# Setup phase of a graph-attention kernel: window features and stray test reworked, intermediates moved to idle PSUM banks, ring regions shrunk, accumulator clear split into four

A Trainium2 kernel in raw Bass, reviewed for correctness before it was run.

## The reference

~~~python
import numpy as np
import jax
import jax.numpy as jnp
def _softmax(x, axis=-1):
    return jax.nn.softmax(x, axis=axis)
def _gelu(x):
    return jax.nn.gelu(x, approximate=True)
def _silu(x):
    return jax.nn.silu(x)
def _sigmoid(x):
    return jax.nn.sigmoid(x)
def _layernorm(x, axis=-1, eps=1e-05):
    m = jnp.mean(x, axis=axis, keepdims=True)
    v = jnp.var(x, axis=axis, keepdims=True)
    return (x - m) / jnp.sqrt(v + eps)
def _scatter_add(tgt, idx, src, axis=0):
    return tgt.at[idx].add(src)
def _segment_sum(src, seg, n):
    return jax.ops.segment_sum(src, seg, n)
kernel_name = 'mk_gnn_resnorm_d1_gnn_r8_db2771'
def setup_inputs(seed: int=0):
    np.random.seed(seed)
    _w = jnp.asarray
    def _rec_inputs():
        import jax
        import jax.numpy as jnp
        _gk = jax.random.key(seed)
        x = -0.000202 + 1 * jax.random.normal(jax.random.fold_in(_gk, 1), (6250, 128), jnp.float32)
        _s = jax.random.randint(jax.random.fold_in(_gk, 2), (100000,), 0, 6250, jnp.int32)
        _d = jax.random.randint(jax.random.fold_in(_gk, 3), (100000,), 0, 6250, jnp.int32)
        _loop = jnp.arange(6250, dtype=jnp.int32)
        src = jnp.concatenate([_s, _d, _loop])
        dst = jnp.concatenate([_d, _s, _loop])
        _o = jnp.argsort(dst, stable=True)
        src = src[_o]
        dst = dst[_o]
        edge_attr_128 = -6.47781e-05 + 0.999943 * jax.random.normal(jax.random.fold_in(_gk, 11), (206250, 128), jnp.float32)
        return (x, src, dst, edge_attr_128)
    x, src, dst, edge_attr_128 = _rec_inputs()
    def _L0_gnn_setup():
        import jax, jax.numpy as jnp
        import numpy as np
        N_NODES = 6250
        N_EDGES = 200000
        DIM_H = 128
        N_HEADS = 8
        OUT_DIM = DIM_H // N_HEADS
        key = jax.random.key(seed)
        ks = jax.random.split(key, 7)
        scale = 1.0 / np.sqrt(DIM_H)
        return {'h': jax.random.normal(ks[0], (N_NODES, DIM_H), dtype=jnp.float32), 'edge_attr': jax.random.normal(ks[1], (N_EDGES, DIM_H), dtype=jnp.float32), 'WQ': jax.random.normal(ks[2], (DIM_H, DIM_H), dtype=jnp.float32) * scale, 'WK': jax.random.normal(ks[3], (DIM_H, DIM_H), dtype=jnp.float32) * scale, 'WV': jax.random.normal(ks[4], (DIM_H, DIM_H), dtype=jnp.float32) * scale, 'WE': jax.random.normal(ks[5], (DIM_H, DIM_H), dtype=jnp.float32) * scale, 'edge_index': jax.random.randint(ks[6], (2, N_EDGES), 0, N_NODES, dtype=jnp.int64)}
    _L0_gnn_all = _L0_gnn_setup()
    _L0_gnn_in = {k: v for k, v in _L0_gnn_all.items() if k in ('WQ', 'WK', 'WV', 'WE')}
    del _L0_gnn_all
    return {'x': x, 'src': src, 'dst': dst, 'edge_attr_128': edge_attr_128, 'L0_gnn_WQ': _L0_gnn_in['WQ'], 'L0_gnn_WK': _L0_gnn_in['WK'], 'L0_gnn_WV': _L0_gnn_in['WV'], 'L0_gnn_WE': _L0_gnn_in['WE']}
def reference(x, src, dst, edge_attr_128, L0_gnn_WQ, L0_gnn_WK, L0_gnn_WV, L0_gnn_WE):
    import jax
    import jax.numpy as jnp
    def _L0_gnn_ref(h, edge_attr, WQ, WK, WV, WE, edge_index):
        import jax, jax.numpy as jnp
        import numpy as np
        N_NODES = 6250
        N_EDGES = 200000
        DIM_H = 128
        N_HEADS = 8
        OUT_DIM = DIM_H // N_HEADS
        N = h.shape[0]
        H, D = (N_HEADS, OUT_DIM)
        Qh = (h @ WQ).reshape(N, H, D)
        Kh = (h @ WK).reshape(N, H, D)
        Vh = (h @ WV).reshape(N, H, D)
        Eh = (edge_attr @ WE).reshape(-1, H, D)
        src, dst = (edge_index[0], edge_index[1])
        inv_sqrt_d = 1.0 / np.sqrt(D).astype(np.float32)
        score = jnp.einsum('ehd,ehd,ehd->eh', Kh[src], Qh[dst], Eh) * inv_sqrt_d
        score = jnp.exp(jnp.clip(score, -5.0, 5.0))
        msg = Vh[src] * score[:, :, None]
        wV = jax.ops.segment_sum(msg, dst, num_segments=N)
        Z = jax.ops.segment_sum(score, dst, num_segments=N)
        h_out = wV / (Z[:, :, None] + 1e-06)
        return h_out.reshape(N, H * D)
    edge_index = jnp.stack([src, dst])
    x = _layernorm(x + _L0_gnn_ref(x, edge_attr_128, L0_gnn_WQ, L0_gnn_WK, L0_gnn_WV, L0_gnn_WE, edge_index), axis=-1)
    return x
_drawn_inputs = setup_inputs
def setup_inputs(seed=0):
    import zlib
    import numpy as np
    out = dict(_drawn_inputs(seed))
    spreads = {}
    factors = {}
    for name, (base, spread) in spreads.items():
        noise = np.random.default_rng([zlib.crc32(name.encode()), seed]).standard_normal(out[name].shape)
        drawn = base * np.exp(spread * noise) if base else spread * noise
        out[name] = jnp.asarray(drawn.astype(out[name].dtype))
    for name, factor in factors.items():
        out[name] = (out[name] * factor).astype(out[name].dtype)
    return out
~~~

## The kernel before

This version passed the check below.

Parts that the change does not touch are left out, as marked.

~~~python
from contextlib import ExitStack
import concourse.bass as bass
from concourse import mybir
P = 128
F32 = mybir.dt.float32
BF16 = mybir.dt.bfloat16
I32 = mybir.dt.int32
U32 = mybir.dt.uint32
ALU = mybir.AluOpType
ACT = mybir.ActivationFunctionType
AX = mybir.AxisListType
HEADS = 8
TURN = 8
RINGS = 20
EARLY_GROUPS = 8
PROJECT_AT = (0, 1, 3, 4, 6, 7, 9, 10)
NEAR = 42
PARTS = 3
QROWS = 4
FEATS = 4
KV_STAGES = 4
Q_STAGES = 3
HOTS = 4
MSGS = 2
XBUFS = 4
ATTRS = 4
LAG = 5
BIG = 1.0e6
HALF_WINDOW, BASE, STRAYS, FIRST, OPEN = range(5)
COLUMN = (1, 0, 1)
REPEATED_EDGE = 1000.0
SCORE_LIMIT = 5.0
Z_EPS = 1e-6
LN_EPS = 1e-5
ROOT_GUESS = 0x5f3759df
NEWTON_STEPS = 3
def past(g, n):
    return g >= n if isinstance(g, int) else True
def graph_attention_layernorm(nc, x, src, dst, edge_attr, wq, wk, wv, we, out):
    n_nodes, dim = x.shape
    n_edges = src.shape[0]
    TILES = 4
    GROUP = TILES * P
    G = -(-n_edges // GROUP)
    REPEATED = G * GROUP - n_edges
    GC = -(-G // P)
    LAST_ROW = (G - 1) % P
    WIN = -(-n_nodes // P)
    LAST_NODES = n_nodes - (WIN - 1) * P
    DH = dim // HEADS
    MW = dim + HEADS
    SCALE = float(DH) ** -0.5
    assert dim == P and SCALE == 0.25
    CW = 4
    CH = -(-WIN // CW)
    HALF = P // 2
    B_LAST = G // TURN
    EARLY = B_LAST - LAG
    LATE = WIN - EARLY
    RES_WIN = -(-(WIN - 1) // TURN)
    STAGES = 10 + 3 * NEWTON_STEPS
    assert STAGES <= 3 * TURN and 0 < LATE <= TILES
    def chunk_windows(c):
        return min(CW, WIN - c * CW)
    CHX = CH + EARLY_GROUPS
    def products_of(c):
        return 2 * c - (c >= CH)
    def odd_copies(c):
        return c - (c >= CH)
    def edge0(g):
        return min(g * GROUP, n_edges - GROUP) if isinstance(g, int) else g * GROUP
    kv_table = nc.dram_tensor("kv_table", [n_nodes, 2 * dim], F32).ap()
    q_table = nc.dram_tensor("q_table", [n_nodes + 1, PARTS * dim], BF16).ap()
    q_rows = q_table.rearrange("n (k d) -> (n k) d", d=dim)
    near_table = nc.dram_tensor("near_table", [GC * P, 3, GROUP], BF16).ap()
    with ExitStack() as ctx:
        def sb(name, shape, dt=F32):
            return ctx.enter_context(nc.sbuf_tensor(name, shape, dt))
        def pb(name, shape):
            return ctx.enter_context(nc.psum_tensor(name, shape, F32))
        def sem(name):
            return ctx.enter_context(nc.semaphore(name))
# ... lines 83 to 104 left out
        w_q = sb("w_q", [P, dim])
        early_xT = sb("early_xT", [P, 2, GROUP])
        coef = sb("coef", [3, P], BF16)
        third = sb("third", [P, 1], I32)
        near_bias = sb("near_bias", [P, 1])
        int_cols = sb("int_cols", [P, GC, 2], I32)
        base_col = sb("base_col", [P, GC])
        place_cols = sb("place_cols", [P, GC, 3])
        one = sb("one", [P, 1])
        minus_one = sb("minus_one", [P, 1])
        cur = sb("cur", [P, 2, TILES])
        zinv = sb("zinv", [P, LATE, HEADS])
        window_y = sb("window_y", [P, 1, dim])
        stats = sb("stats", [P, LATE, 6])
        mean_var = sb("mean_var", [P, LATE, 2])
        var_eps = sb("var_eps", [P, LATE])
        newton = sb("newton", [P, LATE])
        rstd = sb("rstd", [P, LATE])
        late = sb("late", [1, 1])
        x_in = hot[:, 0:XBUFS, :, :]
        x_last = prod[:, 0:dim]
        q_rest = attrT[:, :, :]
        place_rows = hotT[0:3, :, :].rearrange("r s e -> r (s e)").bitcast(I32)[:, 0:G]
        stray_row = msg[0:1, 1, :, :].rearrange("p t m -> p (t m)")[:, 0:G]
        late_y = prod[:, 0:LATE * dim].rearrange("p (w d) -> p w d", d=dim)
        redo_cell = table[0:1, HALF_WINDOW, 0:1]
        x_res = xT[:, :].rearrange("p (w d) -> p w d", d=dim)
        rows = acc[:, :, :].rearrange("p w m -> p (w m)")
        dst_rows = rows[:, 0:GC * GROUP].bitcast(I32).rearrange("p (c e) -> p c e", c=GC)
        near = rows[:, GC * GROUP:2 * GC * GROUP].rearrange("p (c e) -> p c e", c=GC)
        main = rows[:, 2 * GC * GROUP:3 * GC * GROUP].rearrange("p (c e) -> p c e", c=GC)
        repeated = msg[:, 0, :, :].rearrange("p t m -> p (t m)")[:, 0:GROUP]
        SPARE = 7
        kv_stage = kv[:, RINGS - SPARE - KV_STAGES:RINGS - SPARE, :, :]
        assert EARLY_GROUPS <= RINGS - SPARE - KV_STAGES
        spare = kv[:, RINGS - SPARE:RINGS, :, :].rearrange("p s t d -> p (s t d)")
        square = spare[:, 0:GC * GROUP].rearrange("p (c e) -> p c e", c=GC)
        local_rows = spare[:, GC * GROUP:2 * GC * GROUP].rearrange("p (c e) -> p c e", c=GC)
        place_ints = spare[:, GC * GROUP:2 * GC * GROUP].bitcast(I32).rearrange("p (c e) -> p c e", c=GC)
        feat_rows = spare[:, 2 * GC * GROUP:GC * GROUP * 7 // 2].bitcast(BF16)\
            .rearrange("p (c f e) -> p c f e", c=GC, f=3)
        psT = pb("psT", [P, GROUP])
        psF = pb("psF", [P, GROUP])
        psE = pb("psE", [P, 2, GROUP])
        psQ = pb("psQ", [P, 2, GROUP])
        psW = pb("psW", [P, 2, GROUP])
        psX = [psT, psF]
        turn_bank = [psQ[:, 0, :], psQ[:, 1, :], psW[:, 0, :], psW[:, 1, :]]
        rows_zero = sem("rows_zero")
        x_zero = sem("x_zero")
# ... lines 155 to 157 left out
        first_ok = sem("first_ok")
        acc_zero = sem("acc_zero")
        dst_in = sem("dst_in")
        w_kv_in = sem("w_kv_in")
        w_in = sem("w_in")
        x_at = [sem(f"x_at{i}") for i in range(XBUFS)]
        bias_ok = sem("bias_ok")
        prep = sem("prep")
        near_ok = sem("near_ok")
        repeated_set = sem("repeated_set")
        repeated_ok = sem("repeated_ok")
        squared = sem("squared")
        feat_hi = sem("feat_hi")
        feat_lo = sem("feat_lo")
        near_stored = sem("near_stored")
        turned = sem("turned")
        unturned = sem("unturned")
        places_ok = sem("places_ok")
        places_in = sem("places_in")
        x_tr = sem("x_tr")
# ... lines 178 to 248 left out
        def _(sp):
            def load_x(c):
# ... lines 251 to 256 left out
                else:
                    sp.wait_ge(x_zero, 1)
                    sp.dma_start(x_last[0:LAST_NODES, :], x[(WIN - 1) * P:n_nodes, :]).then_inc(x_at[c % XBUFS], 16)
            def load_indices(b):
                first, n = max(b * TURN, 2), min(TURN, G - 1 - b * TURN) - (2 if b == 0 else 0)
# ... lines 262 to 295 left out
            for c in range(CH):
# ... lines 297 to 312 left out
                elif c == CH - 3:
                    for g in range(ATTRS):
                        load_attr(g)
            sp.wait_ge(feat_lo, 1)
            sp.dma_start(near_table.rearrange("(c p) f e -> p c f e", p=P), feat_rows).then_inc(near_stored, 16)
            for c in range(CH):
                if c == 3:
                    sp.wait_ge(places_ok, 1)
                    for row in range(3):
                        sp.dma_start(table[0:1, row, COLUMN[row]:COLUMN[row] + G], place_rows[row:row + 1, :])\
# ... lines 323 to 339 left out
            for i in range(Q_STAGES):
                sp.wait_ge(q_stored[i], 16 * len(range(i, CH, Q_STAGES)))
            for g in range(QROWS):
                load_near_q(g, bases[g])
            sp.wait_ge(x_pad, 1)
            sp.dma_start(x_res[0:LAST_NODES, WIN - 1, :], x[(WIN - 1) * P:n_nodes, :]).then_inc(x_res_in, 16)
            def load_group(g):
                nonlocal bases
# ... lines 348 to 384 left out
            with sp.If(sp.value_load(table[0:1, STRAYS, G:G + 1], min_val=0, max_val=G) > 0):
                with sp.Fori(0, G) as g:
                    nth = sp.value_load(table[0:1, STRAYS, bass.ds(g, 1)], min_val=0, max_val=G)
                    nth_next = sp.value_load(table[0:1, STRAYS, bass.ds(g + 1, 1)], min_val=0, max_val=G)
                    with sp.If(nth_next > nth):
                        first = sp.value_load(table[0:1, FIRST, bass.ds(g, 1)], min_val=0, max_val=n_edges - GROUP)
                        sp.wait_ge(s_added, nth * WIN + 1)
                        sp.sem_inc(stray_go, 1)
                        sp.dma_start(src_idx[:, 0, :], src[bass.ds(first, GROUP)]
# ... lines 394 to 399 left out
            sp.dma_start(out[EARLY * P:(WIN - 1) * P, :].rearrange("(w p) d -> p w d", p=P),
                         x_res[:, EARLY:WIN - 1, :]).then_inc(stored, 16)
            sp.dma_start(out[(WIN - 1) * P:n_nodes, :], x_res[0:LAST_NODES, WIN - 1, :]).then_inc(stored, 16)
            sp.wait_ge(stored, 16 * (EARLY + 2))
            with sp.If(sp.value_load(redo_cell, min_val=0, max_val=G) > 0):
# ... lines 405 to 411 left out
        def _(pool):
# ... lines 413 to 430 left out
            nc.gpsimd.iota(table[0:1, OPEN, B_LAST * TURN:G + 1], [[0, G + 1 - B_LAST * TURN]], base=2 * EARLY,
                           channel_multiplier=0).then_inc(first_ok, 1)
            nc.gpsimd.memset(repeated, 0.0).then_inc(repeated_set, 1)
            pool.wait_ge(repeated_set, 1)
            nc.gpsimd.affine_select(out=repeated.rearrange("p (t q) -> p t q", t=TILES),
# ... lines 436 to 439 left out
            def gather(g):
# ... lines 441 to 446 left out
                if g == EARLY_GROUPS:
                    for i in range(KV_STAGES):
                        pool.wait_ge(kv_stored[i], 16 * len(range(i, CH, KV_STAGES)))
                if g == G - 1:
                    pool.wait_ge(idx_end, 16)
                if g >= RINGS:
                    pool.wait_ge(msg_ok, g - RINGS + 1)
                if g == RINGS - SPARE:
                    pool.wait_ge(near_stored, 16)
                    pool.wait_ge(unturned, 1)
                for t in range(TILES):
                    if g < EARLY_GROUPS:
# ... lines 459 to 470 left out
            with pool.If(pool.value_load(table[0:1, STRAYS, G:G + 1], min_val=0, max_val=G) > 0):
                with pool.Fori(0, G) as g:
                    nth = pool.value_load(table[0:1, STRAYS, bass.ds(g, 1)], min_val=0, max_val=G)
                    nth_next = pool.value_load(table[0:1, STRAYS, bass.ds(g + 1, 1)], min_val=0, max_val=G)
                    with pool.If(nth_next > nth):
                        pool.wait_ge(s_idx, nth * 32 + 32)
                        pool.sem_inc(go, 1)
                        for t in range(TILES):
                            nc.gpsimd.indirect_dma_start(
                                out=kv[:, 0, t, :], out_offset=None, in_=kv_table,
                                in_offset=bass.IndirectOffsetOnAxis(ap=src_idx[:, 0, t:t + 1], axis=0))\
                                .then_inc(s_kv, 16)
                            nc.gpsimd.indirect_dma_start(
                                out=kv[:, 1, t, 0:PARTS * dim // 2].bitcast(BF16), out_offset=None, in_=q_table,
                                in_offset=bass.IndirectOffsetOnAxis(ap=dst_idx[:, t:t + 1], axis=0))\
                                .then_inc(s_kv, 16)
        @block.tensor
        def _(pe):
            pe.wait_ge(const_ready, 1)
            def turn_local():
                pe.wait_ge(prep, 9)
                for t in range(TILES):
                    for c in range(GC):
                        last = nc.tensor.transpose(turn_bank[t][:, c * P:(c + 1) * P],
                                                   local_rows[:, c, t * P:(t + 1) * P], ident[:, :])
                last.then_inc(turned, 1)
            def turn_columns():
                pe.wait_ge(prep, 12)
                for c in range(GC):
                    last = nc.tensor.matmul(psQ[0:3, 0, c * P:(c + 1) * P], place_cols[:, c, :], ident[:, :],
                                            start=True, stop=True)
                last.then_inc(turned, 1)
            def turn_nodes(c):
                if c < CH:
# ... lines 505 to 516 left out
            def kv_products(c):
# ... lines 518 to 521 left out
                for i in range(0, n, 2):
                    if c >= 1:
                        pe.wait_ge(kv_odd if i else kv_even, odd_copies(c) if i else c)
                    for j in range(i, min(i + 2, n)):
                        nodesT = xT[:, (c * CW + j) * P:(c * CW + j + 1) * P] if c < CH \
# ... lines 527 to 530 left out
            def q_products(c):
                if c >= 2:
                    pe.wait_ge(q_sub, c - 1)
                for i in range(chunk_windows(c)):
                    w = c * CW + i
                    last = nc.tensor.matmul(psW[:, c % 2, i * P:(i + 1) * P], xT[:, w * P:(w + 1) * P], w_q[:, :],
                                            start=True, stop=True)
                last.then_inc(q_mm, 1)
            for c in range(CH):
                turn_nodes(c)
                if c >= 1:
                    kv_products(c - 1)
            kv_products(CH - 1)
            turn_local()
            pe.wait_ge(unturned, 1)
            pe.wait_ge(w_in, 32)
            for c in range(CH):
                q_products(c)
                if c == 1:
                    turn_columns()
                if c in PROJECT_AT:
                    early = CH + PROJECT_AT.index(c)
                    turn_nodes(early)
                    if early > CH:
                        kv_products(early - 1)
            kv_products(CHX - 1)
            pe.wait_ge(places_ok, 1)
            pe.wait_ge(kv_even, CHX)
            pe.wait_ge(kv_odd, CHX - 1)
# ... lines 560 to 642 left out
        def _(act):
# ... lines 644 to 647 left out
            def copy_x(c):
# ... lines 649 to 652 left out
                else:
                    n = GROUP
                    to = early_xT[:, c % 2, :]
                    if c >= CH + 2:
                        act.wait_ge(kv_mm, products_of(c - 1))
                nc.scalar.activation(to, psX[c % 2][:, 0:n], ACT.Copy).then_inc(xT_ok, 1)
            def copy_turned():
                act.wait_ge(turned, 1)
                for t in range(TILES):
                    last = nc.scalar.activation(local[:, t, :], turn_bank[t][:, 0:G], ACT.Copy)
                last.then_inc(unturned, 1)
            def copy_kv(c):
                act.wait_ge(kv_mm, products_of(c) + 2)
                if KV_STAGES <= c < CH:
                    act.wait_ge(kv_stored[c % KV_STAGES], c // KV_STAGES * 16)
                to = kv_stage[:, c % KV_STAGES, 2:4, :] if c < CH else kv[:, c - CH, 2:4, :]
                nc.scalar.activation(to, psE[:, 1, :].rearrange("p (w d) -> p w d", w=2), ACT.Copy).then_inc(kv_odd, 1)
            def near_features(c):
                if c == 0:
                    act.wait_ge(near_ok, 1)
                nc.scalar.activation(feat_rows[:, c, 0, :], near[:, c, :], ACT.Copy, bias=-1.0)
                nc.scalar.activation(square[:, c, :], near[:, c, :], ACT.Square, bias=minus_one[:, 0:1])\
                    .then_inc(squared, 1)
            def square_high(c):
                act.wait_ge(squared, c + 1)
                nc.scalar.activation(feat_rows[:, c, 1, :], square[:, c, :], ACT.Copy).then_inc(feat_hi, 1)
            def q_view(c, part):
                return q_stage[:, c % Q_STAGES, 0:chunk_windows(c), part, :]
            def first_part(c):
                act.wait_ge(q_mm, c + 1)
                if c >= Q_STAGES:
                    act.wait_ge(q_stored[c % Q_STAGES], c // Q_STAGES * 16)
                n = chunk_windows(c)
                nc.scalar.activation(q_view(c, 0), psW[:, c % 2, 0:n * P].rearrange("p (w d) -> p w d", d=dim),
                                     ACT.Copy).then_inc(q_hi, 1)
            def second_part(c):
                act.wait_ge(q_sub, c + 1)
                n = chunk_windows(c)
                nc.scalar.activation(q_view(c, 1), q_rest[:, c % 2, 0:n * P].rearrange("p (w d) -> p w d", d=dim),
                                     ACT.Copy).then_inc(q_mid, 1)
            for c in range(CH):
                copy_x(c)
                if c >= 1:
                    copy_kv(c - 1)
                if 6 <= c < 6 + GC:
                    near_features(c - 6)
                if 7 <= c < 7 + GC:
                    square_high(c - 7)
            copy_turned()
            first_part(0)
            for c in range(CH):
                if c in PROJECT_AT:
                    early = CH + PROJECT_AT.index(c)
                    copy_x(early)
                    if early > CH:
                        copy_kv(early - 1)
                if c + 1 < CH:
# ... lines 710 to 712 left out
            def mark(g):
# ... lines 714 to 720 left out
                slot = hot[:, g % HOTS, :, :]
                nc.scalar.activation(slot, slot, ACT.Relu, scale=-1.0, bias=one[:, 0:1]).then_inc(hot_ok, 1)
            def copy_attr(g):
                act.wait_ge(attr_tr, g + 1)
                if g >= 2:
                    act.wait_ge(e_mm, g - 1)
                nc.scalar.activation(attrT[:, g % 2, :], psT[:, :], ACT.Copy).then_inc(attrT_ok, 1)
            def mark_near(g):
                act.wait_ge(feat_mm, g + 1)
                if g >= 2:
                    act.wait_ge(q_sel, g - 1)
                nc.scalar.activation(hotT[:, g % 2, :], psF[:, :], ACT.Relu, bias=near_bias[:, 0:1]).then_inc(hotT_ok, 1)
            def exponentials(g):
                act.wait_ge(clip, g + 1)
# ... lines 735 to 747 left out
            act.wait_ge(bias_ok, 3)
            act.wait_ge(unturned, 1)
            act.wait_ge(w_in, 32)
            act.wait_ge(q_lo, CH)
# ... lines 752 to 759 left out
            with act.If(act.value_load(table[0:1, STRAYS, G:G + 1], min_val=0, max_val=G) > 0):
                with act.Fori(0, G) as g:
                    nth = act.value_load(table[0:1, STRAYS, bass.ds(g, 1)], min_val=0, max_val=G)
                    nth_next = act.value_load(table[0:1, STRAYS, bass.ds(g + 1, 1)], min_val=0, max_val=G)
                    with act.If(nth_next > nth):
                        act.wait_ge(s_tr, nth + 1)
                        nc.scalar.activation(attrT[:, 0, :], psT[:, :], ACT.Copy).then_inc(s_attrT, 1)
                        act.wait_ge(s_clip, nth + 1)
                        nc.scalar.activation(msg[:, 0, :, dim:MW], clipped[:, :].rearrange("p (t h) -> p t h", h=HEADS),
                                             ACT.Exp, scale=SCALE).then_inc(s_exp, 1)
        @block.vector
        def _(dve):
            nc.vector.memset(dst_rows[:, GC - 1, :], 0).then_inc(rows_zero, 1)
            nc.vector.memset(x_last[LAST_NODES // 32 * 32:P, :], 0.0).then_inc(x_zero, 1)
            nc.vector.memset(one[:, :], 1.0)
            nc.vector.memset(minus_one[:, :], -1.0)
            dve.wait_ge(const_ready, 2)
            nc.vector.tensor_scalar(third[:, :], third[:, :], 7, None, ALU.logical_shift_right).then_inc(bias_ok, 1)
            dve.wait_ge(bias_ok, 1)
            nc.vector.scalar_tensor_tensor(near_bias[:, :], third[:, :], -1.0, third[:, :], ALU.mult, ALU.mult)\
                .then_inc(bias_ok, 1)
            dve.wait_ge(bias_ok, 2)
            nc.vector.tensor_scalar(near_bias[:, :], near_bias[:, :], 1.0, None, ALU.add).then_inc(bias_ok, 1)
            def copy_kv(c):
                n = 1 if c == CH - 1 else 2
                dve.wait_ge(kv_mm, products_of(c) + 1)
                if KV_STAGES <= c < CH:
                    dve.wait_ge(kv_stored[c % KV_STAGES], c // KV_STAGES * 16)
                to = kv_stage[:, c % KV_STAGES, 0:n, :] if c < CH else kv[:, c - CH, 0:2, :]
                nc.vector.tensor_copy(to, psE[:, 0, 0:n * 2 * dim].rearrange("p (w d) -> p w d", w=n))\
                    .then_inc(kv_even, 1)
            def q_view(c, part):
                return q_stage[:, c % Q_STAGES, 0:chunk_windows(c), part, :]
            def rest_view(c):
                return q_rest[:, c % 2, 0:chunk_windows(c) * P].rearrange("p (w d) -> p w d", d=dim)
            def after_first(c):
                dve.wait_ge(q_hi, c + 1)
                if c >= 2:
                    dve.wait_ge(q_lo, c - 1)
                full = psW[:, c % 2, 0:chunk_windows(c) * P].rearrange("p (w d) -> p w d", d=dim)
                nc.vector.tensor_tensor(rest_view(c), full, q_view(c, 0), ALU.subtract).then_inc(q_sub, 1)
            def third_part(c):
                dve.wait_ge(q_mid, c + 1)
                nc.vector.tensor_tensor(q_view(c, 2), rest_view(c), q_view(c, 1), ALU.subtract).then_inc(q_lo, 1)
            def by_tile(edges):
                return edges.rearrange("g (p t) -> g t p", t=TILES)
            def in_tiles(edges):
                return edges.rearrange("g (t p) -> g t p", t=TILES)
            def find_bases():
                dve.wait_ge(dst_in, 48)
                half_windows, bases = int_cols[:, :, HALF_WINDOW], int_cols[:, :, BASE]
                nc.vector.tensor_scalar(bases, dst_rows[:, :, 0], n_nodes - NEAR, None, ALU.min).then_inc(prep, 1)
                dve.wait_ge(prep, 1)
                nc.vector.tensor_scalar(half_windows, bases, 6, None, ALU.logical_shift_right)
                nc.vector.tensor_copy(base_col[:, :], bases).then_inc(prep, 1)
                dve.wait_ge(prep, 2)
                for c in range(GC):
                    last = nc.vector.tensor_scalar(in_tiles(near[:, c, :]), by_tile(dst_rows[:, c, :]),
                                                   base_col[:, c:c + 1], None, ALU.subtract)
                last.then_inc(prep, 1)
            def find_main(half):
                dve.wait_ge(prep, 3 + half)
                if half == 0:
                    nc.vector.tensor_scalar(main, near, 0.0, None, ALU.is_ge).then_inc(prep, 1)
                else:
                    nc.vector.scalar_tensor_tensor(main, near, float(NEAR - 1), main, ALU.is_le, ALU.mult)\
                        .then_inc(prep, 1)
            def keep_main():
                dve.wait_ge(prep, 5)
                nc.vector.scalar_tensor_tensor(near, near, 1.0, main, ALU.add, ALU.mult).then_inc(near_ok, 1)
            def find_places(half):
                if half == 0:
                    for c in range(GC):
                        last = nc.vector.tensor_scalar(in_tiles(place_ints[:, c, :]), by_tile(dst_rows[:, c, :]), P - 1,
                                                       None, ALU.bitwise_and)
                    last.then_inc(prep, 1)
                else:
                    dve.wait_ge(prep, 6)
                    nc.vector.tensor_scalar(local_rows, place_ints, 1.0, None, ALU.add).then_inc(prep, 1)
            def keep_places():
                dve.wait_ge(prep, 7)
                nc.vector.tensor_tensor(local_rows, local_rows, main, ALU.mult).then_inc(prep, 1)
                dve.wait_ge(repeated_ok, 1)
                dve.wait_ge(prep, 8)
                nc.vector.tensor_tensor(local_rows[:, GC - 1, :], local_rows[:, GC - 1, :], repeated, ALU.max)\
                    .then_inc(prep, 1)
            def place_groups():
                half_windows, bases = int_cols[:, :, HALF_WINDOW], int_cols[:, :, BASE]
                nc.vector.tensor_scalar(half_windows, half_windows, 2 * (WIN - 1), None, ALU.min)
                nc.vector.tensor_scalar(bases, bases, float(PARTS), None, ALU.mult)
                nc.vector.tensor_reduce(place_cols[:, :, STRAYS], main, AX.X, ALU.min).then_inc(prep, 1)
                dve.wait_ge(prep, 10)
                nc.vector.tensor_copy(place_cols[:, :, 0:STRAYS], int_cols[:, :, :])
                nc.vector.tensor_scalar(place_cols[:, :, STRAYS], place_cols[:, :, STRAYS], -1.0, 1.0, ALU.mult, ALU.add)\
                    .then_inc(prep, 2)
            def square_low(c):
                dve.wait_ge(feat_hi, c + 1)
                last = nc.vector.tensor_tensor(feat_rows[:, c, 2, :], square[:, c, :], feat_rows[:, c, 1, :],
                                               ALU.subtract)
                if c == GC - 1:
                    last.then_inc(feat_lo, 1)
            for c in range(CH):
                copy_kv(c)
                if c == 1:
                    find_bases()
                elif c == 2:
                    find_main(0)
                elif c == 3:
                    find_main(1)
                elif c == 4:
                    keep_main()
                elif c == 5:
                    find_places(0)
                elif c == 6:
                    find_places(1)
                elif c == 7:
                    keep_places()
                elif c == 8:
                    place_groups()
                if c >= CH - GC:
                    square_low(c - (CH - GC))
            after_first(0)
            for c in range(CH):
                if c + 1 < CH:
                    after_first(c + 1)
                third_part(c)
                if c == 1:
                    dve.wait_ge(turned, 2)
                    nc.vector.tensor_copy(place_rows[:, :], psQ[0:3, 0, 0:G]).then_inc(places_ok, 1)
                if c in PROJECT_AT[1:]:
                    copy_kv(CH + PROJECT_AT.index(c) - 1)
            copy_kv(CHX - 1)
            dve.wait_ge(q_mm, CH)
            nc.vector.memset(x_res[LAST_NODES // 32 * 32:P, WIN - 1, :], 0.0).then_inc(x_pad, 1)
            dve.wait_ge(unturned, 1)
            nc.vector.memset(acc[:, :, :], 0.0).then_inc(acc_zero, 1)
            def count_strays():
                flags = table[0:1, STRAYS, 1:G + 1]
                nc.vector.tensor_copy(stray_row, flags).then_inc(count, 1)
                dve.wait_ge(count, 1)
                nc.vector.tensor_tensor_scan(stray_row, stray_row, stray_row, 0.0, ALU.add, ALU.bypass)\
                    .then_inc(count, 1)
                nc.vector.memset(table[0:1, STRAYS, 0:1], 0)
                dve.wait_ge(count, 2)
                nc.vector.tensor_copy(flags, stray_row).then_inc(count, 1)
# ... lines 905 to 907 left out
                nc.vector.scalar_tensor_tensor(stray_row, table[0:1, OPEN, 1:G + 1], float(2 * EARLY), half_windows,
                                               ALU.min, ALU.is_gt).then_inc(count, 1)
                dve.wait_ge(count, 4)
                nc.vector.tensor_reduce(late[:, :], stray_row, AX.X, ALU.max).then_inc(count, 1)
                dve.wait_ge(count, 5)
                nc.vector.tensor_tensor(redo_cell, late[:, :], table[0:1, STRAYS, G:G + 1], ALU.max)\
                    .then_inc(table_ok, 1)
                dve.wait_ge(table_ok, 1)
            def scores(g, meanwhile):
# ... lines 917 to 924 left out
                nc.vector.tensor_tensor(tiles, kv[:, u, :, 0:dim],
                                        psE[:, g % 2, :].rearrange("p (t d) -> p t d", d=dim), ALU.mult).then_inc(ke, 1)
                meanwhile(0)
                dve.wait_ge(ke, g + 1)
                dve.wait_ge(q_sel, g + 1)
                nc.vector.tensor_tensor(prod[:, :], prod[:, :], psQ[:, g % 2, :], ALU.mult).then_inc(keq, 1)
                meanwhile(1)
                dve.wait_ge(keq, g + 1)
# ... lines 933 to 940 left out
                nc.vector.tensor_scalar(clipped[:, :], score[:, :], SCORE_LIMIT / SCALE, -SCORE_LIMIT / SCALE,
                                        ALU.min, ALU.max).then_inc(clip, 1)
            def messages(g):
                dve.wait_ge(exp_ok, g + 1)
                nc.vector.tensor_tensor(per_head(msg[:, g % MSGS, :, 0:dim]), per_head(kv[:, g % RINGS, :, dim:2 * dim]),
                                        exp_scores(g).unsqueeze(3).to_broadcast([P, TILES, HEADS, DH]),
                                        ALU.mult).then_inc(msg_ok, 1)
            def load_windows(g, n):
                half_windows = load_row(mybir.EngineType.DVE, HALF_WINDOW, g, n, 2 * (WIN - 1))
                return [((h + 1) // 2, h // 2) for h in half_windows]
            def add_sums(g, windows):
# ... lines 952 to 958 left out
                last.then_inc(added, 1)
            def finish(stage, w, n, rows, mark, before):
                windows = bass.ds(w, n)
                v, t, r = var_eps[:, 0:n], newton[:, 0:n], rstd[:, 0:n]
# ... lines 963 to 1001 left out
                last.then_inc(mark, 1)
            def step(g, windows, w=None):
                u = g % TURN
                def meanwhile(i):
                    if i == 0 and g >= 2:
                        add_sums(g - 2, windows)
                    if i == 1 and g >= 1:
                        messages(g - 1)
                    if w is not None and 3 * u + i < STAGES:
                        finish(3 * u + i, w, 1, window_y[:, :, :], finished, w * STAGES)
                scores(g, meanwhile)
            dve.wait_ge(acc_zero, 1)
            dve.wait_ge(places_in, 48)
            windows = load_windows(0, TURN - 2)
            count_strays()
            for u in range(TURN):
                step(u, windows[u - 2] if u >= 2 else None)
            for b in range(1, LAG):
                windows = load_windows(b * TURN - 2, TURN)
                for u in range(TURN):
                    step(b * TURN + u, windows[u])
# ... lines 1023 to 1036 left out
            with dve.If(dve.value_load(table[0:1, STRAYS, G:G + 1], min_val=0, max_val=G) > 0):
                with dve.Fori(0, G) as g:
                    nth = dve.value_load(table[0:1, STRAYS, bass.ds(g, 1)], min_val=0, max_val=G)
                    nth_next = dve.value_load(table[0:1, STRAYS, bass.ds(g + 1, 1)], min_val=0, max_val=G)
                    with dve.If(nth_next > nth):
                        dve.wait_ge(s_added, nth * WIN + 1)
                        where = local[:, :, bass.ds(g, 1)].rearrange("p t a -> p (t a)")
                        nc.vector.tensor_scalar(cur[:, 1, :], where, 0.0, None, ALU.is_equal)
# ... lines 1045 to 1047 left out
                        dve.wait_ge(s_cur, nth * 3 + 1)
                        nc.vector.tensor_tensor(cur[:, 0, :], cur[:, 0, :], cur[:, 1, :], ALU.mult).then_inc(s_cur, 1)
                        dve.wait_ge(s_cur, nth * 3 + 2)
                        nc.vector.tensor_scalar(cur[:, 0, :], cur[:, 0, :], BIG, None, ALU.add).then_inc(s_cur, 1)
                        dve.wait_ge(s_e, nth + 1)
                        dve.wait_ge(s_kv, nth * (2 * TILES * 16) + 2 * TILES * 16)
# ... lines 1054 to 1059 left out
                        dve.wait_ge(s_step, nth * 4 + 1)
                        nc.vector.tensor_tensor(q_sum, q_sum, q_parts[:, :, 2, :], ALU.add).then_inc(s_step, 1)
                        dve.wait_ge(s_step, nth * 4 + 2)
                        nc.vector.tensor_tensor(prod[:, :], prod[:, :], q_sum.rearrange("p t d -> p (t d)"), ALU.mult)\
                            .then_inc(s_step, 1)
                        dve.wait_ge(s_step, nth * 4 + 3)
                        nc.vector.tensor_reduce(score[:, :], prod[:, :].rearrange("p (a d) -> p a d", d=DH), AX.X,
                                                ALU.add).then_inc(s_step, 1)
                        dve.wait_ge(s_step, nth * 4 + 4)
                        nc.vector.tensor_scalar(clipped[:, :], score[:, :], SCORE_LIMIT / SCALE, -SCORE_LIMIT / SCALE,
                                                ALU.min, ALU.max).then_inc(s_clip, 1)
                        dve.wait_ge(s_exp, nth + 1)
                        nc.vector.tensor_tensor(
# ... lines 1073 to 1075 left out
                        with dve.Fori(0, WIN) as w:
# ... lines 1077 to 1084 left out
                            nc.vector.tensor_scalar(cur[:, 0, :], cur[:, 0, :], float(P), None, ALU.subtract)
                            nc.vector.tensor_tensor(at, psW[:, 0, 0:MW], at, ALU.add).then_inc(s_added, 1)
                            dve.wait_ge(s_added, k + 1)
            for stage in range(STAGES):
# ... lines 1089 to 1094 left out
_INS = ["x", "src", "dst", "edge_attr_128", "L0_gnn_WQ", "L0_gnn_WK", "L0_gnn_WV", "L0_gnn_WE"]
_OUT = ((6250, 128), "float32")
def kernel(**inputs):
# ... lines 1098 to 1103 left out
    for name in _INS:
        a = _np.ascontiguousarray(inputs[name])
        arrays[f"in_{name}_dram"] = a
        args.append(nc.dram_tensor(f"in_{name}_dram", a.shape, _mybir.dt.from_np(a.dtype), kind="ExternalInput").ap())
    args.append(nc.dram_tensor("out_0_dram", _OUT[0], _mybir.dt.from_np(_np.dtype(_OUT[1])), kind="ExternalOutput").ap())
# ... lines 1109 to 1112 left out
~~~

## The change

The change shortens and spreads out the setup work before the main edge loop. The node offset of each edge is clamped to -1..42, and one absolute distance from the centre replaces the two-sided mask both for zeroing stray places and for flagging groups with strays. The distances, the squares and the query remainders move into the idle `psQ`/`psW` banks, which frees SBUF and cuts `SPARE` from 7 ring slots to 5. The clear of `acc` becomes four pieces issued between query chunks, and the group table is turned earlier.

~~~diff
--- before.py
+++ after.py
@@ -13,8 +13,9 @@
 TURN = 8
 RINGS = 20
 EARLY_GROUPS = 8
 PROJECT_AT = (0, 1, 3, 4, 6, 7, 9, 10)
+ZERO_AT = (2, 5, 8, 11)
 NEAR = 42
 PARTS = 3
 QROWS = 4
 FEATS = 4
@@ -62,8 +63,9 @@
     assert STAGES <= 3 * TURN and 0 < LATE <= TILES
     def chunk_windows(c):
         return min(CW, WIN - c * CW)
     CHX = CH + EARLY_GROUPS
+    ZERO_WIN = -(-WIN // len(ZERO_AT))
     def products_of(c):
         return 2 * c - (c >= CH)
     def odd_copies(c):
         return c - (c >= CH)
@@ -110,9 +112,10 @@
         int_cols = sb("int_cols", [P, GC, 2], I32)
         base_col = sb("base_col", [P, GC])
         place_cols = sb("place_cols", [P, GC, 3])
         one = sb("one", [P, 1])
-        minus_one = sb("minus_one", [P, 1])
+        centre = sb("centre", [P, 1])
+        far_col = sb("far_col", [P, GC])
         cur = sb("cur", [P, 2, TILES])
         zinv = sb("zinv", [P, LATE, HEADS])
         window_y = sb("window_y", [P, 1, dim])
         stats = sb("stats", [P, LATE, 6])
@@ -122,27 +125,24 @@
         rstd = sb("rstd", [P, LATE])
         late = sb("late", [1, 1])
         x_in = hot[:, 0:XBUFS, :, :]
         x_last = prod[:, 0:dim]
-        q_rest = attrT[:, :, :]
         place_rows = hotT[0:3, :, :].rearrange("r s e -> r (s e)").bitcast(I32)[:, 0:G]
         stray_row = msg[0:1, 1, :, :].rearrange("p t m -> p (t m)")[:, 0:G]
         late_y = prod[:, 0:LATE * dim].rearrange("p (w d) -> p w d", d=dim)
         redo_cell = table[0:1, HALF_WINDOW, 0:1]
         x_res = xT[:, :].rearrange("p (w d) -> p w d", d=dim)
         rows = acc[:, :, :].rearrange("p w m -> p (w m)")
         dst_rows = rows[:, 0:GC * GROUP].bitcast(I32).rearrange("p (c e) -> p c e", c=GC)
         near = rows[:, GC * GROUP:2 * GC * GROUP].rearrange("p (c e) -> p c e", c=GC)
-        main = rows[:, 2 * GC * GROUP:3 * GC * GROUP].rearrange("p (c e) -> p c e", c=GC)
         repeated = msg[:, 0, :, :].rearrange("p t m -> p (t m)")[:, 0:GROUP]
-        SPARE = 7
+        SPARE = 5
         kv_stage = kv[:, RINGS - SPARE - KV_STAGES:RINGS - SPARE, :, :]
         assert EARLY_GROUPS <= RINGS - SPARE - KV_STAGES
         spare = kv[:, RINGS - SPARE:RINGS, :, :].rearrange("p s t d -> p (s t d)")
-        square = spare[:, 0:GC * GROUP].rearrange("p (c e) -> p c e", c=GC)
-        local_rows = spare[:, GC * GROUP:2 * GC * GROUP].rearrange("p (c e) -> p c e", c=GC)
-        place_ints = spare[:, GC * GROUP:2 * GC * GROUP].bitcast(I32).rearrange("p (c e) -> p c e", c=GC)
-        feat_rows = spare[:, 2 * GC * GROUP:GC * GROUP * 7 // 2].bitcast(BF16)\
+        local_rows = spare[:, 0:GC * GROUP].rearrange("p (c e) -> p c e", c=GC)
+        place_ints = spare[:, 0:GC * GROUP].bitcast(I32).rearrange("p (c e) -> p c e", c=GC)
+        feat_rows = spare[:, GC * GROUP:GC * GROUP * 5 // 2].bitcast(BF16)\
             .rearrange("p (c f e) -> p c f e", c=GC, f=3)
         psT = pb("psT", [P, GROUP])
         psF = pb("psF", [P, GROUP])
         psE = pb("psE", [P, 2, GROUP])
@@ -163,8 +163,9 @@
         x_at = [sem(f"x_at{i}") for i in range(XBUFS)]
         bias_ok = sem("bias_ok")
         prep = sem("prep")
         near_ok = sem("near_ok")
+        away = sem("away")
         repeated_set = sem("repeated_set")
         repeated_ok = sem("repeated_ok")
         squared = sem("squared")
         feat_hi = sem("feat_hi")
@@ -488,8 +489,9 @@
         def _(pe):
             pe.wait_ge(const_ready, 1)
             def turn_local():
                 pe.wait_ge(prep, 9)
+                pe.wait_ge(feat_lo, 1)
                 for t in range(TILES):
                     for c in range(GC):
                         last = nc.tensor.transpose(turn_bank[t][:, c * P:(c + 1) * P],
                                                    local_rows[:, c, t * P:(t + 1) * P], ident[:, :])
@@ -542,13 +544,12 @@
                     kv_products(c - 1)
             kv_products(CH - 1)
             turn_local()
             pe.wait_ge(unturned, 1)
+            turn_columns()
             pe.wait_ge(w_in, 32)
             for c in range(CH):
                 q_products(c)
-                if c == 1:
-                    turn_columns()
                 if c in PROJECT_AT:
                     early = CH + PROJECT_AT.index(c)
                     turn_nodes(early)
                     if early > CH:
@@ -669,14 +670,16 @@
                 nc.scalar.activation(to, psE[:, 1, :].rearrange("p (w d) -> p w d", w=2), ACT.Copy).then_inc(kv_odd, 1)
             def near_features(c):
                 if c == 0:
                     act.wait_ge(near_ok, 1)
-                nc.scalar.activation(feat_rows[:, c, 0, :], near[:, c, :], ACT.Copy, bias=-1.0)
-                nc.scalar.activation(square[:, c, :], near[:, c, :], ACT.Square, bias=minus_one[:, 0:1])\
-                    .then_inc(squared, 1)
+                nc.scalar.activation(turn_bank[c], near[:, c, :], ACT.Abs, bias=centre[:, 0:1]).then_inc(away, 1)
+                nc.scalar.activation(feat_rows[:, c, 0, :], near[:, c, :], ACT.Copy)
+            def square(c):
+                act.wait_ge(prep, 8)
+                nc.scalar.activation(turn_bank[c], near[:, c, :], ACT.Square).then_inc(squared, 1)
             def square_high(c):
                 act.wait_ge(squared, c + 1)
-                nc.scalar.activation(feat_rows[:, c, 1, :], square[:, c, :], ACT.Copy).then_inc(feat_hi, 1)
+                nc.scalar.activation(feat_rows[:, c, 1, :], turn_bank[c], ACT.Copy).then_inc(feat_hi, 1)
             def q_view(c, part):
                 return q_stage[:, c % Q_STAGES, 0:chunk_windows(c), part, :]
             def first_part(c):
                 act.wait_ge(q_mm, c + 1)
@@ -687,18 +690,20 @@
                                      ACT.Copy).then_inc(q_hi, 1)
             def second_part(c):
                 act.wait_ge(q_sub, c + 1)
                 n = chunk_windows(c)
-                nc.scalar.activation(q_view(c, 1), q_rest[:, c % 2, 0:n * P].rearrange("p (w d) -> p w d", d=dim),
+                nc.scalar.activation(q_view(c, 1), psQ[:, c % 2, 0:n * P].rearrange("p (w d) -> p w d", d=dim),
                                      ACT.Copy).then_inc(q_mid, 1)
             for c in range(CH):
                 copy_x(c)
                 if c >= 1:
                     copy_kv(c - 1)
-                if 6 <= c < 6 + GC:
-                    near_features(c - 6)
-                if 7 <= c < 7 + GC:
-                    square_high(c - 7)
+                if 4 <= c < 4 + GC:
+                    near_features(c - 4)
+                elif 8 <= c < 8 + GC:
+                    square(c - 8)
+                if 9 <= c < 9 + GC:
+                    square_high(c - 9)
             copy_turned()
             first_part(0)
             for c in range(CH):
                 if c in PROJECT_AT:
@@ -771,9 +776,9 @@
         def _(dve):
             nc.vector.memset(dst_rows[:, GC - 1, :], 0).then_inc(rows_zero, 1)
             nc.vector.memset(x_last[LAST_NODES // 32 * 32:P, :], 0.0).then_inc(x_zero, 1)
             nc.vector.memset(one[:, :], 1.0)
-            nc.vector.memset(minus_one[:, :], -1.0)
+            nc.vector.memset(centre[:, :], -(NEAR - 1) / 2)
             dve.wait_ge(const_ready, 2)
             nc.vector.tensor_scalar(third[:, :], third[:, :], 7, None, ALU.logical_shift_right).then_inc(bias_ok, 1)
             dve.wait_ge(bias_ok, 1)
             nc.vector.scalar_tensor_tensor(near_bias[:, :], third[:, :], -1.0, third[:, :], ALU.mult, ALU.mult)\
@@ -790,9 +795,9 @@
                     .then_inc(kv_even, 1)
             def q_view(c, part):
                 return q_stage[:, c % Q_STAGES, 0:chunk_windows(c), part, :]
             def rest_view(c):
-                return q_rest[:, c % 2, 0:chunk_windows(c) * P].rearrange("p (w d) -> p w d", d=dim)
+                return psQ[:, c % 2, 0:chunk_windows(c) * P].rearrange("p (w d) -> p w d", d=dim)
             def after_first(c):
                 dve.wait_ge(q_hi, c + 1)
                 if c >= 2:
                     dve.wait_ge(q_lo, c - 1)
@@ -814,86 +819,85 @@
                 nc.vector.tensor_copy(base_col[:, :], bases).then_inc(prep, 1)
                 dve.wait_ge(prep, 2)
                 for c in range(GC):
                     last = nc.vector.tensor_scalar(in_tiles(near[:, c, :]), by_tile(dst_rows[:, c, :]),
-                                                   base_col[:, c:c + 1], None, ALU.subtract)
+                                                   base_col[:, c:c + 1], -1.0, ALU.subtract, ALU.max)
                 last.then_inc(prep, 1)
-            def find_main(half):
-                dve.wait_ge(prep, 3 + half)
-                if half == 0:
-                    nc.vector.tensor_scalar(main, near, 0.0, None, ALU.is_ge).then_inc(prep, 1)
-                else:
-                    nc.vector.scalar_tensor_tensor(main, near, float(NEAR - 1), main, ALU.is_le, ALU.mult)\
-                        .then_inc(prep, 1)
-            def keep_main():
-                dve.wait_ge(prep, 5)
-                nc.vector.scalar_tensor_tensor(near, near, 1.0, main, ALU.add, ALU.mult).then_inc(near_ok, 1)
+            def bound_near():
+                dve.wait_ge(prep, 3)
+                for c in range(GC):
+                    last = nc.vector.tensor_scalar(near[:, c, :], near[:, c, :], float(NEAR), None, ALU.min)
+                last.then_inc(near_ok, 1)
             def find_places(half):
-                if half == 0:
-                    for c in range(GC):
+                if half == 1:
+                    dve.wait_ge(prep, 4)
+                for c in range(GC):
+                    if half == 0:
                         last = nc.vector.tensor_scalar(in_tiles(place_ints[:, c, :]), by_tile(dst_rows[:, c, :]), P - 1,
                                                        None, ALU.bitwise_and)
-                    last.then_inc(prep, 1)
-                else:
-                    dve.wait_ge(prep, 6)
-                    nc.vector.tensor_scalar(local_rows, place_ints, 1.0, None, ALU.add).then_inc(prep, 1)
-            def keep_places():
-                dve.wait_ge(prep, 7)
-                nc.vector.tensor_tensor(local_rows, local_rows, main, ALU.mult).then_inc(prep, 1)
+                    else:
+                        last = nc.vector.tensor_scalar(local_rows[:, c, :], place_ints[:, c, :], 1.0, None, ALU.add)
+                last.then_inc(prep, 1)
+            def keep_places(c):
+                dve.wait_ge(prep, 5)
+                dve.wait_ge(away, c + 1)
+                last = nc.vector.scalar_tensor_tensor(local_rows[:, c, :], turn_bank[c], NEAR / 2, local_rows[:, c, :],
+                                                      ALU.is_le, ALU.mult)
+                if c < GC - 1:
+                    nc.vector.tensor_reduce(far_col[:, c:c + 1], turn_bank[c], AX.X, ALU.max)
+                    return
+                last.then_inc(prep, 1)
+                nc.vector.tensor_reduce(far_col[:, c:c + 1], turn_bank[c], AX.X, ALU.max).then_inc(prep, 2)
                 dve.wait_ge(repeated_ok, 1)
                 dve.wait_ge(prep, 8)
-                nc.vector.tensor_tensor(local_rows[:, GC - 1, :], local_rows[:, GC - 1, :], repeated, ALU.max)\
-                    .then_inc(prep, 1)
+                nc.vector.tensor_tensor(local_rows[:, c, :], local_rows[:, c, :], repeated, ALU.max).then_inc(prep, 1)
             def place_groups():
                 half_windows, bases = int_cols[:, :, HALF_WINDOW], int_cols[:, :, BASE]
                 nc.vector.tensor_scalar(half_windows, half_windows, 2 * (WIN - 1), None, ALU.min)
-                nc.vector.tensor_scalar(bases, bases, float(PARTS), None, ALU.mult)
-                nc.vector.tensor_reduce(place_cols[:, :, STRAYS], main, AX.X, ALU.min).then_inc(prep, 1)
+                nc.vector.tensor_scalar(bases, bases, float(PARTS), None, ALU.mult).then_inc(prep, 1)
                 dve.wait_ge(prep, 10)
                 nc.vector.tensor_copy(place_cols[:, :, 0:STRAYS], int_cols[:, :, :])
-                nc.vector.tensor_scalar(place_cols[:, :, STRAYS], place_cols[:, :, STRAYS], -1.0, 1.0, ALU.mult, ALU.add)\
+                nc.vector.tensor_scalar(place_cols[:, :, STRAYS], far_col[:, :], NEAR / 2, None, ALU.is_gt)\
                     .then_inc(prep, 2)
             def square_low(c):
                 dve.wait_ge(feat_hi, c + 1)
-                last = nc.vector.tensor_tensor(feat_rows[:, c, 2, :], square[:, c, :], feat_rows[:, c, 1, :],
+                last = nc.vector.tensor_tensor(feat_rows[:, c, 2, :], turn_bank[c], feat_rows[:, c, 1, :],
                                                ALU.subtract)
                 if c == GC - 1:
                     last.then_inc(feat_lo, 1)
             for c in range(CH):
                 copy_kv(c)
                 if c == 1:
                     find_bases()
                 elif c == 2:
-                    find_main(0)
+                    bound_near()
                 elif c == 3:
-                    find_main(1)
+                    find_places(0)
                 elif c == 4:
-                    keep_main()
-                elif c == 5:
-                    find_places(0)
-                elif c == 6:
                     find_places(1)
-                elif c == 7:
-                    keep_places()
-                elif c == 8:
+                elif 5 <= c < 5 + GC:
+                    keep_places(c - 5)
+                elif c == 5 + GC:
                     place_groups()
-                if c >= CH - GC:
-                    square_low(c - (CH - GC))
+                if c >= CH - GC + 1:
+                    square_low(c - (CH - GC + 1))
+            square_low(GC - 1)
+            dve.wait_ge(turned, 2)
+            nc.vector.tensor_copy(place_rows[:, :], psQ[0:3, 0, 0:G]).then_inc(places_ok, 1)
+            dve.wait_ge(places_ok, 1)
             after_first(0)
             for c in range(CH):
                 if c + 1 < CH:
                     after_first(c + 1)
                 third_part(c)
-                if c == 1:
-                    dve.wait_ge(turned, 2)
-                    nc.vector.tensor_copy(place_rows[:, :], psQ[0:3, 0, 0:G]).then_inc(places_ok, 1)
+                if c in ZERO_AT:
+                    i = ZERO_AT.index(c)
+                    nc.vector.memset(acc[:, i * ZERO_WIN:min((i + 1) * ZERO_WIN, WIN), :], 0.0).then_inc(acc_zero, 1)
                 if c in PROJECT_AT[1:]:
                     copy_kv(CH + PROJECT_AT.index(c) - 1)
             copy_kv(CHX - 1)
             dve.wait_ge(q_mm, CH)
             nc.vector.memset(x_res[LAST_NODES // 32 * 32:P, WIN - 1, :], 0.0).then_inc(x_pad, 1)
-            dve.wait_ge(unturned, 1)
-            nc.vector.memset(acc[:, :, :], 0.0).then_inc(acc_zero, 1)
             def count_strays():
                 flags = table[0:1, STRAYS, 1:G + 1]
                 nc.vector.tensor_copy(stray_row, flags).then_inc(count, 1)
                 dve.wait_ge(count, 1)
@@ -1009,9 +1013,9 @@
                         messages(g - 1)
                     if w is not None and 3 * u + i < STAGES:
                         finish(3 * u + i, w, 1, window_y[:, :, :], finished, w * STAGES)
                 scores(g, meanwhile)
-            dve.wait_ge(acc_zero, 1)
+            dve.wait_ge(acc_zero, len(ZERO_AT))
             dve.wait_ge(places_in, 48)
             windows = load_windows(0, TURN - 2)
             count_strays()
             for u in range(TURN):
~~~

## The check

The check is the build for the chip, then a run in the instruction-level simulator with its race detector on. The run must end, and the outputs must be finite and agree with the reference within bounds. The ways it can end:

A. it passes
B. a data race: two accesses to the same memory (SBUF, PSUM or DRAM) that nothing orders, a PSUM bank conflict among them
C. a semaphore race: a wait that different increments can meet, or an increment or clear that is not ordered with a wait and can change what the wait sees
D. deadlock or hang: instructions wait on each other for ever, whether the build finds the cycle, the simulator stops, or the run times out
E. NaN or inf turns up in an output or on the way
F. wrong values: finite, but they differ from the reference by more than the check allows
G. a read of memory that was never written or still holds another tile's data, or an access out of bounds
H. the build refuses the kernel: no space, an operand or instruction that the hardware rules do not allow, or a check of the builder such as low-precision accumulation
I. the chip stops the program with an error

## The review, before the run

Numbers used: G=403, GC=4, WIN=49, CH=13, CHX=21, MW=136.

**PSUM banks in setup (most new sharing).**
- ACT writes `turn_bank[c]` with `ACT.Abs` in trips 4..7. DVE reads it in `keep_places(c)` after `dve.wait_ge(away, c + 1)`.
- ACT overwrites the bank with squares only after `act.wait_ge(prep, 8)`. The count 8 is reached only by the `tensor_reduce(...).then_inc(prep, 2)` of the last c, so both DVE reads of all four banks are done.
- `square_high` waits on `squared`, and `square_low` waits on `feat_hi`.
- PE's `turn_local` now has `pe.wait_ge(feat_lo, 1)`. That covers the last DVE read and, through `feat_hi`, the last ACT read.
- PE uses only `psT`, `psF` and `psE` in this phase.

**Query remainders in `psQ`.**
- `turn_columns` writes `psQ[0:3, 0]` after `unturned`. DVE copies it after `turned` 2 and waits on `places_ok` before `after_first(0)` overwrites the bank.
- Per chunk, the chain `q_sub`, `q_mid`, `q_lo` orders the DVE write, ACT read and DVE read on bank c%2. `after_first(c+2)` follows `third_part(c)`.
- The main loop reuses `psQ` from PE. `pe.wait_ge(kv_even, CHX)` needs 13+7+1=21 increments, and the 21st is `copy_kv(CHX - 1)`, issued after `third_part(12)`. The bank is therefore drained.
- Each DVE instruction has one PSUM tensor input, and all PSUM writes are fp32, as the Trainium skill's "PSUM — Partial Sum Buffer" requires.

**`prep` counts.** Bases 1, base_col 2, near 3, place_ints 4, local 5, last masked local 6, last reduce 8, repeated 9, bases scaled 10, columns 12. The old waits for 9 (`turn_local`) and 12 (`turn_columns`) keep their meaning. All increments come from DVE in order.

**Deadlock (least trusted place).** ACT now stalls in trip 8 at `act.wait_ge(prep, 8)`, which DVE raises after `copy_kv(8)`.
- That copy needs the first product of chunk 8, which PE issues after `turn_nodes(9)`. ACT has by then done `copy_x(8)` and `copy_kv(7)`, so `psX` slot 1, `xT` of chunk 8 and `kv_odd` 8 are all available.
- `kv_stored[0]` at 32 needs only chunk 4 stored.
- `prep` reaches 8 before DVE waits on `repeated_ok`.
- `keep_places(c)` in DVE trip 5+c needs `away` from ACT trip 4+c, which precedes the `copy_x(5+c)` that DVE's own `copy_kv(5+c)` already required.
- The tail also resolves: `square_low(3)` needs ACT trip 12, and PE has finished `kv_products(12)` before it waits on `feat_lo`.

**Ring layout.**
- Five slots hold 5120 words: `local_rows` takes 2048 and `feat_rows` 3072 words (6144 bf16 = 4·3·512), an exact fit.
- `kv_stage` is slots 11..14. Gathers there follow the `kv_stored` waits at g=8. Slots 15..19 follow `near_stored` and `unturned` at g=15.
- Early groups use slots 0..7, below 11.

**`acc` clear.**
- Pieces of 13, 13, 13 and 10 windows cover 49. All four trips lie below 13, and the consumer waits for `len(ZERO_AT)`.
- Aliased `near` was last read by ACT `square(3)`, which DVE has seen through `feat_hi` 4. `dst_rows` was read only by DVE.

**Numerics.**
- Members 0..41 lie at most 20.5 from the centre, and -1 and 42 lie at 21.5, so the threshold 21 separates them exactly.
- Squares go up to 1764. bf16(1764)=1760 with remainder 4, so the split is exact.
- A stray can lie at 42, unlike before. Its local place is 0, so it adds nothing to a window. With about 33 sorted edges per node, a group spans about 16 nodes, so strays should not occur here.

**Initialisation and build.** Row block 3 is zeroed, so `near` is fully written. `centre` precedes `near_ok` on DVE. `far_col` costs 16 bytes per partition, and there is one extra semaphore. `q_rest`, `main` and `minus_one` have no visible use left.

A 89%, B 3%, C 1%, D 2%, E 0.5%, F 2%, G 1%, H 1%, I 0.5%
Forecast: A

## The result

The version passed the check. It also gave the right result on a Trainium2 chip.

## An earlier try

An earlier version of this change failed with a data race:

~~~text
RaceCondition: Single-core race (core 0)
WRITE(psQ) without proper synchronization with prior op READ(psQ) which is DVE instruction #57, but this WRITE is only synchronized with DVE instructions through #56.
Prior Instruction I-32339 : DVE TensorCopy wait:S[turned]>=2 out=[dt.int32@hotT_set:[[512, 3], [1, 403]]] in=[dt.float32@psQ_set:[[1024, 3], [1, 403]]]  update:S[places_ok]++1
Current Instruction I-32341 : DVE TensorTensor wait:S[q_hi]>=1 out=[dt.float32@psQ_set:[[1024, 128], [1, 512]]] in=[dt.float32@psW_set:[[1024, 128], [1, 512]], dt.bfloat16@q_stage_set:[[4608, 128], [384, 4], [1, 128]]] op=AluOpType.subtract  update:S[q_sub]++1
~~~

From that version to this one:

~~~diff
--- before.py
+++ after.py
@@ -877,18 +877,19 @@
                 elif 5 <= c < 5 + GC:
                     keep_places(c - 5)
                 elif c == 5 + GC:
                     place_groups()
                 if c >= CH - GC + 1:
                     square_low(c - (CH - GC + 1))
             square_low(GC - 1)
             dve.wait_ge(turned, 2)
             nc.vector.tensor_copy(place_rows[:, :], psQ[0:3, 0, 0:G]).then_inc(places_ok, 1)
+            dve.wait_ge(places_ok, 1)
             after_first(0)
             for c in range(CH):
                 if c + 1 < CH:
                     after_first(c + 1)
                 third_part(c)
                 if c in ZERO_AT:
                     i = ZERO_AT.index(c)
                     nc.vector.memset(acc[:, i * ZERO_WIN:min((i + 1) * ZERO_WIN, WIN), :], 0.0).then_inc(acc_zero, 1)
                 if c in PROJECT_AT[1:]:
~~~

## Why

**What the earlier try decides.** `psQ` bank 0 holds the turned group columns and is then reused for the query remainders. The earlier version lacked only the line `dve.wait_ge(places_ok, 1)` before `after_first(0)`, and it failed. The detector named the copy into `place_rows` as the prior read and the `ALU.subtract` into `psQ` as the write.

Both instructions are on the Vector engine, in program order. The subtract's own wait was `q_hi>=1`, raised by the Scalar engine, and nothing on that path had waited for the copy. The detector therefore counted the subtract as ordered only "through #56". The copy itself raises `places_ok`, so the added wait is satisfied only once that read is over. In the version before the change the remainders lay in `attrT`, so the two never shared memory.

**Later chunks of the remainders.** `after_first(c)` writes bank c % 2 again after `dve.wait_ge(q_lo, c - 1)`. That count is reached when `third_part(c - 2)` finishes. `third_part` had itself waited for `q_mid`, so the Scalar read of that bank is over too.

**Distances replaced by squares in `turn_bank`.** The last `keep_places` raises `prep` from 5 to 6 with the mask and to 8 with the reduce. `act.wait_ge(prep, 8)` is thus met only after both reads of bank 3, and banks 0 to 2 were read earlier on the same engine. A wait for 6 would not by itself cover the last reduce. In the lines shown another chain also does: `copy_kv(10)`, which the Scalar engine runs before `square(3)`, needs a product that waited for `kv_even` at 10, and the Vector engine raises that in its trip 9, after the reduce (not run).

**Squares replaced by transposes.** `pe.wait_ge(feat_lo, 1)` holds `turn_local` back. `feat_lo` comes from the last `square_low`, which waited for `feat_hi`, so both engines have finished with the squares. The old wait, `prep` at 9, would not be enough, since the squares start once `prep` is 8 (not run).

**Turned places replaced by columns.** `turn_columns()` now stands after `pe.wait_ge(unturned, 1)`, and `unturned` is raised by the last Scalar copy out of the four banks.

**Progress.** In trip 8 the Scalar engine runs `copy_x(8)` and `copy_kv(7)` and then blocks on `prep` 8. The Vector engine raises that count in its own trip 8, after `copy_kv(8)`. In the lines shown, the first product of chunk 8 needs only `kv_even` at 8, and its second needs `kv_odd` at 8. The Scalar engine reaches `kv_odd` 8 before it blocks, `kv_even` 8 comes from the Vector engine's trip 7, which does not depend on the block, and the run ended.

**Clearing `acc` in pieces.** The pieces cover 13, 13, 13 and 10 windows, 49 in all, and the consumer waits for `len(ZERO_AT)`. Left at 1, that wait would have covered only the first piece (not run). The last reader of `near` in `acc` is `square(3)`. `square_high(3)` follows its `squared` count, and `square_low(3)` waits for `feat_hi` 4 before any piece is cleared. The reads of `dst_rows` were closed earlier by Vector waits on `prep` 1, 3 and 4.

**Numbers.** Members 0 to 41 are at most 20.5 from the centre, and the clamped strays at -1 and 42 are 21.5 away, so `NEAR / 2` = 21 separates them. The largest square, 1764, splits into 1760 and 4 in bf16 without loss.

**Not settled.** With about 33 edges per node a group of 512 sorted edges spans about 16 nodes, so these inputs probably raise no stray flag. The new stray test is then shown only to return "no stray". Whether the earlier version gives wrong numbers on a chip was not run.

## On a chip

The chip run gave the right result, but it is one result on one set of inputs. The new test takes `ACT.Abs` from an activation table; the Trainium skill's "ScalarE: Activation LUTs" says a function missing from the active set returns wrong values without a fault, and that the back end normally places the load that prevents this; it also lists abs among the functions present in every set. The threshold's margin of 0.5 on either side rests on the code.

## The review in hindsight

The forecast was right. The deciding step was "DVE copies it after `turned` 2 and waits on `places_ok` before `after_first(0)` overwrites the bank". The earlier try shows that exactly this line separates a race from a pass. The count of `prep` up to 8 and the cover given by `feat_lo` were also worked out correctly.

Two steps lean on program order where a wait is what counts. "`after_first(c+2)` follows `third_part(c)`" is not itself an ordering for the detector; the line that closes it is `dve.wait_ge(q_lo, c - 1)`, though the review had named `q_lo` in the chain just before. "`dst_rows` was read only by DVE" likewise needs a wait that covers those reads; here the waits on `prep` 1, 3 and 4 already close them.

The review marked deadlock as its least trusted place, though its figures put a race (3%) above a deadlock (2%). The place that had actually broken was the reuse of a bank by a single engine.

## What to carry to other kernels

When an intermediate moves into a buffer that was idle, list every earlier user of that buffer, those on the same engine included, and name the wait that closes each one. Here the race detector did not accept program order on one engine as ordering a write after a read; it accepted a wait on the reader's own semaphore. Where one bank takes several roles in turn, check that each hand-over waits for counts reached only after every reader of the previous role, on every engine, has finished.
